# A change to a kernel

A Trainium2 kernel in Tile for eight cores. Each change is traced through the code before it is run; then its result is given, and at the end why.

## The inputs

From the reference program:

~~~python
kernel_name = 'mk_sandwich_d1_jaxref_r4_ffcc90'
~~~

The reference program's inputs, by name, type and shape, before any split over the cores:

~~~text
L0_attn_x: bfloat16 [4, 512, 512]
L0_attn_wq: bfloat16 [2048, 512]
L0_attn_wk: bfloat16 [512, 512]
L0_attn_wv: bfloat16 [512, 512]
L0_attn_wo: bfloat16 [512, 2048]
L0_attn_q_norm_w: bfloat16 [2048]
L0_attn_k_norm_w: bfloat16 [512]
L0_ffn_gate_w: bfloat16 [1408, 512]
L0_ffn_up_w: bfloat16 [1408, 512]
L0_ffn_down_w: bfloat16 [512, 1408]
L0_ffn_gate_s: bfloat16 [1408]
L0_ffn_up_s: bfloat16 [1408]
L0_ffn_down_s: bfloat16 [512]
~~~

## The kernel

This version passes the check below.

~~~python
import numpy as np
import concourse.bass as bass
import concourse.tile as tile
from concourse import mybir
from concourse.kernels.custom_comms.operand import get_peer_info
from concourse.bass_isa import ReduceOp
from concourse.libnrt import ArmIdentity
from concourse.masks import make_identity
BF = mybir.dt.bfloat16
F32 = mybir.dt.float32
ALU = mybir.AluOpType
ACT = mybir.ActivationFunctionType
ENG = mybir.EngineType
AX = mybir.AxisListType
GROUPS = [list(range(8))]
JS = ("core_a", "core_b")
ALL = ("core_a", "core_b", "hbm")
NH = 32
ND = 4
REDOERS = (ENG.PE, ENG.DVE, ENG.Activation, ENG.Pool)
NV = NH - ND
VC = 66
LOW, HIGH, HIGH_SUM = float(np.exp(-42.0)), float(np.exp(30.0)), float(np.exp(32.0))
def decay_tables():
    s = np.arange(128)[:, None, None]
    off = np.array([0, 128, 256])[None, :, None]
    slope = (2.0 ** (-0.25 * np.arange(ND, NH)))[None, None, :]
    return np.exp(slope * (s - off - 64.0)).astype(np.float32)
def input_shard_spec():
    return {
        "L0_attn_x": (JS, None, None),
        "L0_attn_wq": (JS, "hbm"),
        "L0_attn_wk": (JS, "hbm"),
        "L0_attn_wv": (JS, "hbm"),
        "L0_attn_wo": ("hbm", JS),
        "L0_ffn_gate_w": (ALL, None),
        "L0_ffn_up_w": (ALL, None),
        "L0_ffn_gate_s": (ALL,),
        "L0_ffn_up_s": (ALL,),
        "L0_ffn_down_w": (ALL, None),
        "L0_ffn_down_s": (ALL,),
    }
class Serial:
    def __init__(self, nc, sem):
        self.sem, self.count, self.last = sem, 0, None
        self.vector, self.scalar, self.gpsimd, self.tensor = (
            SerialEngine(self, e) for e in (nc.vector, nc.scalar, nc.gpsimd, nc.tensor))
    def finish(self, end):
        self.vector.engine.wait_ge(self.sem, self.count)
        self.vector.engine.sem_inc(end, 1)
class SerialEngine:
    def __init__(self, serial, engine):
        self.serial, self.engine = serial, engine
    def __getattr__(self, name):
        op, s, e = getattr(self.engine, name), self.serial, self.engine
        def issue(*args, **kw):
            if s.count and (s.last is not e or e is s.gpsimd.engine):
                e.wait_ge(s.sem, s.count)
            op(*args, **kw).then_inc(s.sem, 1)
            s.count += 1
            s.last = e
        return issue
class Scratch:
    def __init__(self, tiles):
        self.tiles, self.turn = tiles, {}
    def tile(self, shape, dtype, name, tag=None, bufs=1):
        ring = self.tiles[tag or name]
        n = self.turn[tag or name] = self.turn.get(tag or name, -1) + 1
        return ring[n % len(ring)]
def kernel(tc, ins, outs):
    with (
        tc.sbuf_pool(name="const", bufs=1) as cp,
        tc.sbuf_pool(name="work", bufs=4) as wp,
        tc.psum_pool(name="ps", bufs=4) as pp,
        tc.manual_schedule(),
    ):
        body(tc, ins, outs, cp, wp, pp)
def body(tc, ins, outs, cp, wp, pp):
    nc = tc.nc
    out = outs[0]
    X = ins["L0_attn_x"]
    par = nc.sync.partition_id() % 2
    def bank(dtype=F32, cols=512, tag="s"):
        return pp.tile([128, cols], dtype, name="ps" + tag, tag=tag, bufs=4 if tag == "s" else 2)
    ident = cp.tile([128, 128], BF, name="ident")
    make_identity(nc, ident[:])
    ones = cp.tile([128, 128], BF, name="ones")
    nc.vector.memset(ones[:], 1.0)
    junk_in = cp.tile([128, 512], BF, name="junk_in", tag="junk")
    nc.vector.memset(junk_in[:], 0.0)
    mhalf = cp.tile([128, 4], F32, name="mhalf")
    nc.vector.memset(mhalf[:], -0.5)
    blk = cp.tile([128, 2], BF, name="blk")
    nc.vector.memset(blk[:], 0.0)
    for h in range(2):
        nc.vector.memset(blk[64 * h:64 * h + 64, h:h + 1], 1.0)
    wk_n = cp.tile([128, 256], BF, name="wk_n")
    nc.scalar.dma_start(out=wk_n[:], in_=ins["L0_attn_wk"][:, :])
    xs = cp.tile([128, 4, 512], BF, name="xs")
    nc.sync.dma_start(
        out=xs[:, 0:2, :],
        in_=X[0, bass.ds((1 - par) * 128, 256), :].rearrange("(t p) d -> p t d", p=128))
    nc.sync.dma_start(out=xs[:, 2, :], in_=X[0, bass.ds((3 - par) * 128, 128), :])
    nc.sync.dma_start(out=xs[:, 3, :], in_=X[0, bass.ds(par * 128, 128), :])
    wq_n = cp.tile([128, 4, 256], BF, name="wq_n")
    wq_v = ins["L0_attn_wq"].rearrange("(h r d) m -> h d r m", h=2, r=4)
    for h in range(2):
        nc.scalar.dma_start(out=wq_n[64 * h:64 * h + 64], in_=wq_v[h])
    wv_n = cp.tile([128, 256], BF, name="wv_n")
    nc.scalar.dma_start(out=wv_n[:], in_=ins["L0_attn_wv"][:, :])
    ftab = nc.inline_tensor(decay_tables(), name="decays")
    fac = cp.tile([128, 3, NV], F32, name="fac")
    nc.sync.dma_start(out=fac[:], in_=ftab[:, :, :])
    warm = cp.tile([128, 1], F32, name="warm")
    nc.scalar.activation(warm[:], mhalf[:, 0:1], ACT.Exp)
    qn = cp.tile([32, 2, 64], BF, name="qn")
    kn = cp.tile([8, 2, 64], BF, name="kn")
    nc.sync.dma_start(
        out=qn[:], in_=ins["L0_attn_q_norm_w"].rearrange("(h o d) -> h o d", o=1, d=64)
        .to_broadcast([32, 2, 64]))
    nc.sync.dma_start(
        out=kn[:], in_=ins["L0_attn_k_norm_w"].rearrange("(h o d) -> h o d", o=1, d=64)
        .to_broadcast([8, 2, 64]))
    table = nc.inline_tensor(
        np.stack([np.zeros((128, 1)), np.ones((128, 1))]).astype(np.float32), name="parity")
    flag = cp.tile([128, 1], F32, name="flag")
    wo_n = cp.tile([128, 2, 512], BF, name="wo_n")
    gun = [cp.tile([88, 2, 512], BF, name=f"{nm}n") for nm in ("gate", "up")]
    sbc = [cp.tile([128, 176], BF, name=f"{nm}c") for nm in ("gate", "up")]
    dn = cp.tile([64, 1408], BF, name="dn", tag="dn")
    dc = cp.tile([128, 64], BF, name="dc")
    def late_loads(after):
        first = nc.sync.dma_start(
            out=wo_n[:], in_=ins["L0_attn_wo"].rearrange("(t p) c -> p t c", p=128))
        tc.add_manual_dep(
            first.ins, after.ins.name,
            mybir.DependencyInfo(mybir.DependencyClass.Sync, mybir.DependencyReason.DATA),
            reason="loads behind the gather")
        nc.sync.dma_start(
            out=flag[:], in_=table[bass.ds(par, 1), :, :].rearrange("a p o -> (a p) o"))
        for i, nm in enumerate(("gate", "up")):
            nc.sync.dma_start(
                out=gun[i][:], in_=ins[f"L0_ffn_{nm}_w"].rearrange("(t p) d -> p t d", t=2))
            nc.sync.dma_start(
                out=sbc[i][:],
                in_=ins[f"L0_ffn_{nm}_s"].rearrange("(o p) -> o p", o=1).to_broadcast([128, 176]))
        nc.sync.dma_start(out=dn[:], in_=ins["L0_ffn_down_w"][:, :])
        nc.sync.dma_start(
            out=dc[:], in_=ins["L0_ffn_down_s"].rearrange("(o p) -> o p", o=1).to_broadcast([128, 64]))
    sk = cp.tile([128, 256], BF, name="sk")
    sq = cp.tile([128, 1024], BF, name="sq")
    sv = cp.tile([128, 256], BF, name="sv")
    so = cp.tile([128, 1024], BF, name="so")
    sgu = cp.tile([128, 8, 176], BF, name="sgu")
    sd = cp.tile([128, 704], BF, name="sd")
    gk = cp.tile([128, 8, 256], BF, name="gk", tag="gk")
    gq = cp.tile([128, 8, 1024], BF, name="gq", tag="gq")
    gv = cp.tile([128, 8, 256], BF, name="gv", tag="gv")
    go = cp.tile([128, 8, 1024], BF, name="go")
    ggu = cp.tile([128, 8, 8, 176], BF, name="ggu")
    gd = cp.tile([128, 8, 704], BF, name="gd")
    st1 = cp.tile([128, 4, 6], F32, name="st1")
    mv1 = cp.tile([128, 4, 2], F32, name="mv1")
    sm1 = cp.tile([128, 1], F32, name="sm1")
    nm1 = cp.tile([128, 4], F32, name="nm1")
    hT = cp.tile([128, 4, 512], BF, name="hT")
    rs1 = cp.tile([128, 4], F32, name="rs1")
    ev1 = cp.tile([128, 4], F32, name="ev1")
    kraw = cp.tile([128, 4, 512], BF, name="kraw", tag="D")
    kT = cp.tile([128, 4, 512], BF, name="kT")
    ksq = cp.tile([128, 4, 512], BF, name="ksq", tag="C")
    rk = cp.tile([128, 4], F32, name="rk")
    V = [cp.tile([128, 8, VC], BF, name=f"V{i}") for i in range(5)]
    for i in range(4):
        nc.gpsimd.memset(V[i][:, :, 64:VC], 1.0)
    dist = cp.tile([128, 3, 128], F32, name="dist")
    nc.gpsimd.iota(dist[:], [[128, 3], [1, 128]], base=0, channel_multiplier=-1,
                   allow_small_or_imprecise_dtypes=True)
    nc.gpsimd.affine_select(out=dist[:], in_=dist[:], pattern=[[128, 3], [1, 128]], base=0,
                            channel_multiplier=-1, compare_op=ALU.is_ge, fill=1.0e6)
    nc.gpsimd.affine_select(out=dist[:], in_=dist[:], pattern=[[-128, 3], [-1, 128]], base=256,
                            channel_multiplier=1, compare_op=ALU.is_ge, fill=1.0e6)
    dec = cp.tile([128, 3, ND, 128], BF, name="dec")
    frep = cp.tile([128, 3, NV, VC], BF, name="frep", tag="frep")
    nc.gpsimd.memset(frep[:, :, :, 65:VC], 1.0)
    rcs = cp.tile([128, 2, 8, 4, 2], F32, name="rcs")
    acc = cp.tile([128, 8], F32, name="acc")
    wcol = cp.tile([128, 4, 4], F32, name="wcol")
    knt = cp.tile([128, 8], F32, name="knt")
    pieces = [(gk, sk), (gq, sq), (gv, sv), (go, so), (ggu, sgu), (gd, sd)]
    with tc.collective(
        replica_groups=GROUPS, shared_outs=[g[:] for g, _ in pieces], sems=len(pieces)
    ) as cc:
        def gather(n):
            g, src = pieces[n]
            cc.remote_dma_broadcast_einops(
                g[:], src[:], remote_sem=cc.sems[n],
                repeat="R p k f -> S p k R f" if g is ggu else "R p f -> S p R f")
            cc.wait_inc(cc.sems[n], 16, acquire=[g[:]])
        def transposes(blocks, tag="s"):
            pt = bank(BF, 1024, tag=tag)
            for o, src in blocks:
                p, n = src.shape[0], src.shape[1]
                nc.tensor.transpose(pt[0:n, o:o + p], src, ident[0:p, 0:p])
            return pt
        def spread_factors(u, q):
            sl = slice(7 * q, 7 * q + 7)
            nc.gpsimd.tensor_copy(frep[:, u, sl, 0:65], fac[:, u, sl].unsqueeze(2).to_broadcast([128, 7, 65]))
        pt = transposes([(128 * k, wk_n[:, 128 * k:128 * k + 128]) for k in range(2)])
        nc.vector.tensor_copy(sk[:], pt[:, 0:256])
        gather(0)
        for k in range(2):
            pt = transposes([(128 * r, wq_n[:, r, 128 * k:128 * k + 128]) for r in range(4)])
            if k == 0:
                nc.vector.tensor_copy(sq[:, 0:512], pt[:, 0:512])
            else:
                nc.scalar.copy(sq[:, 512:1024], pt[:, 0:512])
        gather(1)
        svp = transposes([(128 * k, wv_n[:, 128 * k:128 * k + 128]) for k in range(2)], tag="f")
        for q in range(4):
            spread_factors(0, q)
        hn = [wp.tile([128, 512], BF, name="hn", bufs=4) for _ in range(4)]
        def bn(i):
            nc.vector.bn_stats(st1[:, i, :], xs[:, i, :])
        def ag(i):
            nc.vector.bn_aggr(mv1[:, i, :], st1[:, i, :])
        def neg(i):
            nc.vector.tensor_scalar(nm1[:, i:i + 1], mv1[:, i, 0:1], -1.0, None, op0=ALU.mult)
        def centre(i):
            nc.scalar.activation(hn[i][:], xs[:, i, :], ACT.Identity, bias=nm1[:, i:i + 1])
        def flip(i):
            pt = transposes([(128 * k, hn[i][:, 128 * k:128 * k + 128]) for k in range(4)])
            nc.vector.tensor_copy(hT[:, :, 128 * i:128 * i + 128],
                                  pt[:, 0:512].rearrange("p (k t) -> p k t", k=4))
        junk = bank(tag="O")
        def heat(n):
            for _ in range(n):
                nc.tensor.matmul(junk[:], lhsT=ones[:], rhs=junk_in[:], start=True, stop=True)
        heat(5)
        bn(0)
        bn(1)
        ag(0)
        neg(0)
        bn(2)
        ag(1)
        neg(1)
        ag(2)
        nc.scalar.activation(hn[3][:], xs[:, 3, :], ACT.Copy, accum_out=sm1[:])
        centre(0)
        nc.vector.tensor_scalar(hn[2][:], xs[:, 2, :], mv1[:, 2, 0:1], None, op0=ALU.subtract)
        nc.vector.tensor_scalar(nm1[:, 3:4], sm1[:], 1.0 / 512, None, op0=ALU.mult)
        nc.vector.tensor_scalar(hn[3][:], xs[:, 3, :], nm1[:, 3:4], None, op0=ALU.subtract)
        centre(1)
        flip(0)
        heat(1)
        flip(2)
        flip(3)
        flip(1)
        late_loads(nc.scalar.copy(sv[:], svp[:, 0:256]))
        gather(2)
        bn(3)
        ag(3)
        nc.vector.tensor_scalar(rs1[:], mv1[:, :, 1], 1e-5, None, op0=ALU.add)
        nc.vector.tensor_scalar(ev1[:], rs1[:], 1e-6, None, op0=ALU.mult)
        for q in range(4):
            spread_factors(1, q)
        nc.gpsimd.tensor_tensor(rs1[:], rs1[:], mhalf[:], op=ALU.pow)
        for j in range(4):
            ps = bank()
            for kt in range(4):
                nc.tensor.matmul(
                    ps[:], lhsT=gk[:, 2 * j + kt // 2, 128 * (kt % 2):128 * (kt % 2) + 128],
                    rhs=hT[:, kt, :], start=kt == 0, stop=kt == 3)
            nc.scalar.activation(ksq[:, j, :], ps[:], ACT.Square)
            nc.scalar.activation(dec[:, 0:3, j, :], dist[:], ACT.Exp, scale=-(2.0 ** (-0.25 * j)))
            nc.vector.tensor_copy(kraw[:, j, :], ps[:])
        def rsqrt(dst, scale, eps):
            nc.vector.scalar_tensor_tensor(dst, dst, scale, eps, op0=ALU.mult, op1=ALU.add)
            nc.gpsimd.tensor_tensor(dst, dst, mhalf[:, 0:dst.shape[1]], op=ALU.pow)
        def k_sums():
            hk = bank(tag="O")
            for t in range(4):
                for j in range(4):
                    c = (t * 4 + j) * 2
                    nc.tensor.matmul(hk[:, c:c + 2], lhsT=ksq[:, j, 128 * t:128 * t + 128],
                                     rhs=blk[:], start=True, stop=True)
            nc.vector.reduce_sum(rk[:], hk[:, 0:32].rearrange("p (t c) -> p t c", t=4), axis=AX.X)
            rsqrt(rk[:], 1.0 / 512, ev1[:])
        pt = bank(BF, 1024, tag="O")
        nc.tensor.transpose(pt[:, 0:32], qn[:].rearrange("h i d -> h (i d)"), ident[0:32, 0:32])
        nc.tensor.transpose(pt[:, 32:40], kn[:].rearrange("h i d -> h (i d)"), ident[0:8, 0:8])
        nc.vector.tensor_scalar(knt[:], pt[:, 32:40], 0.125, None, op0=ALU.mult)
        for h in range(2):
            sl = slice(64 * h, 64 * h + 64)
            qv = pt[sl, 0:32].rearrange("p (j h r) -> p j h r", j=4, h=2)[:, :, h, :]
            kv = knt[sl].rearrange("p (j h) -> p j h", h=2)[:, :, h:h + 1].to_broadcast([64, 4, 4])
            nc.vector.tensor_tensor(wcol[sl], qv, kv, op=ALU.mult)
        qT = [[None] * 4 for _ in range(2)]
        qsq, qw, rqs, hss = [None] * 2, [None] * 2, [None] * 2, [None] * 2
        for qt in range(2):
            qsq[qt] = [cp.tile([128, 512], BF, name=f"qsq{qt}{j}", tag=f"qsq{j}") for j in range(4)]
            qw[qt] = [cp.tile([128, 512], BF, name=f"qw{qt}{j}", tag=f"qw{j}") for j in range(4)]
        qps = {}
        def q_mm(qt, j, r0, r1, tag="f"):
            if r0 == 0:
                qps[qt, j] = bank(tag=tag)
            ps = qps[qt, j]
            for r in range(r0, r1):
                for kt in range(4):
                    o = ((kt % 2) * 4 + r) * 128
                    nc.tensor.matmul(
                        ps[:, 128 * r:128 * r + 128], lhsT=gq[:, 2 * j + kt // 2, o:o + 128],
                        rhs=hT[:, kt, 256 + 128 * qt:384 + 128 * qt], start=kt == 0, stop=kt == 3)
        def q_evac(qt, j):
            ps = qps[qt, j]
            nc.scalar.activation(qsq[qt][j][:], ps[:], ACT.Square)
            nc.vector.tensor_tensor(
                qw[qt][j][:].rearrange("p (r t) -> p r t", r=4), ps[:].rearrange("p (r t) -> p r t", r=4),
                wcol[:, j, :].unsqueeze(2).to_broadcast([128, 4, 128]), op=ALU.mult)
        def q_sums(qt, tag):
            hs = bank(tag=tag)
            for j in range(4):
                for r in range(4):
                    c = (4 * j + r) * 2
                    nc.tensor.matmul(hs[:, c:c + 2], lhsT=qsq[qt][j][:, 128 * r:128 * r + 128],
                                     rhs=blk[:], start=True, stop=True)
            rq = cp.tile([128, 1], F32, name=f"rq{qt}")
            nc.vector.reduce_sum(rq[:], hs[:, 0:32], axis=AX.X)
            rsqrt(rq[:], 1.0 / 2048, ev1[:, 2 + qt:3 + qt])
            rqs[qt] = rq
        def diag(cols, nm):
            n = len(cols)
            dg = cp.tile([128, n, 128], BF, name=f"dg{nm}", tag=f"dg{n}")
            for t, c in enumerate(cols):
                nc.vector.tensor_scalar(dg[:, t, :], ident[:], c, None, op0=ALU.mult)
            return dg
        def spread(dg, nm, tag, copy):
            n = dg.shape[1]
            sp = bank(tag=tag)
            nc.tensor.matmul(sp[:, 0:128 * n], lhsT=ones[:], rhs=dg[:].rearrange("p t c -> p (t c)"),
                             start=True, stop=True)
            b = cp.tile([128, n, 128], BF, name=f"sp{nm}", tag=f"sp{n}")
            copy(b[:].rearrange("p t c -> p (t c)"), sp[:, 0:128 * n])
            return b
        rqb = {}
        def q_spread(qt, tag):
            rqb[qt] = spread(diag([rqs[qt][:]], f"q{qt}"), f"q{qt}", tag, nc.vector.tensor_copy)
        def q_scale(qt, j):
            t = qT[qt][j] = cp.tile([128, 512], BF, name=f"qT{qt}{j}")
            nc.vector.tensor_tensor(
                t[:].rearrange("p (r t) -> p r t", r=4),
                qw[qt][j][:].rearrange("p (r t) -> p r t", r=4),
                rqb[qt][:].to_broadcast([128, 4, 128]), op=ALU.mult)
        gv_v = gv[:].rearrange("p (j x) f -> p j x f", x=2)
        vps = {}
        def v_mm(i, k0, k1, tag="f"):
            if k0 == 0:
                vps[i] = bank(tag=tag)
            for kt in range(k0, k1):
                nc.tensor.matmul(
                    vps[i][:], lhsT=hT[:, kt, 128 * i:128 * i + 128],
                    rhs=gv_v[:, :, kt // 2, 128 * (kt % 2):128 * (kt % 2) + 128],
                    start=kt == 0, stop=kt == 3)
        def v_evac(i):
            nc.scalar.activation(V[i][:, :, 0:64], vps[i][:].rearrange("p (g d) -> p g d", g=8),
                                 ACT.Copy, scale=rs1[:, i:i + 1])
        vd = {}
        for slot, u in ((0, 2), (1, 1), (2, 0), (3, 0), (4, 1)):
            vd[slot] = cp.tile([128, NV, VC], BF, name=f"vd{slot}")
        def v_decay(slot, u, j):
            g0, g1 = max(2 * j, ND // 4), 2 * j + 2
            sl = slice(4 * g0 - ND, 4 * g1 - ND)
            eng = nc.gpsimd if u == 1 else nc.vector
            eng.tensor_tensor(
                vd[slot][:, sl].rearrange("p (g r) d -> p g r d", r=4),
                V[slot][:, g0:g1, :].unsqueeze(2).to_broadcast([128, g1 - g0, 4, VC]),
                frep[:, u, sl].rearrange("p (g r) d -> p g r d", r=4), op=ALU.mult)
        def send_wo(t):
            pt = transposes([(256 * r + 128 * t, wo_n[:, t, 128 * r:128 * r + 128]) for r in range(4)], tag="O")
            nc.scalar.copy(
                so[:].rearrange("p (r t f) -> p r t f", r=4, t=2)[:, :, t, :],
                pt[:, 0:1024].rearrange("p (r t f) -> p r t f", r=4, t=2)[:, :, t, :])
            if t == 1:
                gather(3)
        def send_gu(i):
                pt = transposes([(k * 176 + 88 * t, gun[i][:, t, 128 * k:128 * k + 128])
                                 for t in range(2) for k in range(4)], tag="f")
                pv = pt[:, 0:704].rearrange("p (k f) -> p k f", k=4)
                sb = sbc[i][:].unsqueeze(1).to_broadcast([128, 4, 176])
                nc.vector.tensor_tensor(sgu[:, 4 * i:4 * i + 4, :], pv, sb, op=ALU.mult)
                if i == 1:
                    gather(4)
        def send_d():
            pt = transposes([(64 * m, dn[:, 128 * m:128 * m + 128]) for m in range(11)], tag="f")
            nc.vector.tensor_tensor(
                sd[:].rearrange("p (m f) -> p m f", m=11), pt[:, 0:704].rearrange("p (m f) -> p m f", m=11),
                dc[:].unsqueeze(1).to_broadcast([128, 11, 64]), op=ALU.mult)
            gather(5)
        def k_scale(j):
            nc.vector.tensor_tensor(kT[:, j, :], kraw[:, j, :], rkb.rearrange("p t c -> p (t c)"), op=ALU.mult)
        def v_flag():
            nc.vector.tensor_scalar(V[4][:], V[0][:], flag[:], None, op0=ALU.mult)
        q_mm(1, 0, 0, 4)
        q_evac(1, 0)
        k_sums()
        q_mm(1, 1, 0, 4)
        q_evac(1, 1)
        q_mm(1, 2, 0, 4, "s")
        dgk = diag([rk[:, t:t + 1] for t in range(4)], "k")
        q_evac(1, 2)
        q_mm(1, 3, 0, 4, "s")
        q_evac(1, 3)
        rkb = spread(dgk, "k", "O", nc.scalar.copy)[:]
        v_mm(3, 0, 4)
        for q in range(4):
            spread_factors(2, q)
        q_sums(1, "O")
        v_mm(0, 0, 4)
        k_scale(0)
        k_scale(1)
        v_evac(3)
        send_wo(0)
        q_spread(1, "O")
        send_wo(1)
        q_scale(1, 0)
        v_evac(0)
        q_scale(1, 1)
        UNITS = (((0, 2), (2, 0), (1, 1)), ((3, 0), (4, 1)))
        a_t = [cp.tile([128, 2048], BF, name=f"a{qt}", tag=("gv", "gk")[qt]) for qt in range(2)]
        aT = [cp.tile([128, 16, 128], BF, name=f"aT{qt}", tag=("D", "aT")[qt]) for qt in range(2)]
        pairs = [(qt, j, n) for qt in (1, 0) for j in range(4) for n in range(len(UNITS[qt]))]
        sps, probs = {}, {}
        def scores(k):
            qt, j, n = pairs[k]
            slot = UNITS[qt][n][0] % 4
            sps[k] = []
            for h in range(2):
                sl = slice(64 * h, 64 * h + 64)
                ps = bank()
                nc.tensor.matmul(ps[:], lhsT=kT[sl, j, 128 * slot:128 * slot + 128],
                                 rhs=qT[qt][j][sl, :], start=True, stop=True)
                sps[k].append(ps)
        def exps(k):
            qt, j, n = pairs[k]
            u = UNITS[qt][n][1]
            for h in range(2):
                g = 2 * j + h
                p = wp.tile([128, 512], BF, name="p", bufs=12)
                if g == 0:
                    i = 3 * qt + n
                    nc.scalar.activation(p[:], sps[k][h][:], ACT.Exp, accum_out=acc[:, i:i + 1])
                else:
                    nc.scalar.activation(p[:], sps[k][h][:], ACT.Exp)
                if 4 * g < ND:
                    nc.vector.tensor_tensor(
                        p[:], p[:], dec[:, u, 4 * g:4 * g + 4, :].rearrange("p r t -> p (r t)"), op=ALU.mult)
                elif u in (0, 2):
                    sgn = 1 if u == 0 else -1
                    pv = p[:].rearrange("p (r t) -> p r t", r=4)
                    nc.gpsimd.affine_select(
                        out=pv, in_=pv, pattern=[[0, 4], [sgn, 128]], base=0,
                        channel_multiplier=-sgn, compare_op=ALU.is_ge, fill=0.0)
                probs[qt, j, n, h] = p
        def pv(qt, j):
            for h in range(2):
                g = 2 * j + h
                O = bank(tag="O")
                for r in range(4):
                    for n, (slot, u) in enumerate(UNITS[qt]):
                        head = 4 * g + r
                        rhs = V[slot][:, g, :] if head < ND else vd[slot][:, head - ND, :]
                        nc.tensor.matmul(
                            O[:, VC * r:VC * r + VC], lhsT=probs[qt, j, n, h][:, 128 * r:128 * r + 128],
                            rhs=rhs, start=n == 0, stop=n == len(UNITS[qt]) - 1)
                Ov = O[:, 0:4 * VC].rearrange("p (r c) -> p r c", c=VC)
                nc.vector.reciprocal(rcs[:, qt, g], Ov[:, :, 64:VC])
                nc.vector.tensor_tensor(
                    a_t[qt][:, 256 * g:256 * g + 256].rearrange("p (r d) -> p r d", r=4),
                    Ov[:, :, 0:64], rcs[:, qt, g, :, 0:1].to_broadcast([128, 4, 64]), op=ALU.mult)
        def flip_a(qt, j):
            pt = transposes([(128 * i, a_t[qt][:, 512 * j + 128 * i:512 * j + 128 * i + 128])
                             for i in range(4)], tag="f")
            nc.vector.tensor_copy(aT[qt][:, 4 * j:4 * j + 4, :],
                                  pt[:, 0:512].rearrange("p (i t) -> p i t", i=4))
        go_v = go[:].rearrange("p s (r f) -> p s r f", r=4)
        ggu_v = ggu[:].rearrange("p k s f -> p k (s f)")
        x1 = cp.tile([128, 2, 512], F32, name="x1", tag="C")
        hd = cp.tile([128, 2, 11, 128], BF, name="hd", tag="frep")
        h2T = [cp.tile([128, 4, 128], BF, name=f"h2T{qt}") for qt in range(2)]
        ys = {}
        def norm_stats(src, nm):
            st = cp.tile([128, 6], F32, name=f"st{nm}")
            mv = cp.tile([128, 2], F32, name=f"mv{nm}")
            sc = cp.tile([128, 2], F32, name=f"sc{nm}")
            nc.vector.bn_stats(st[:], src)
            nc.vector.bn_aggr(mv[:], st[:])
            nc.vector.tensor_scalar(sc[:, 1:2], mv[:, 1:2], 1e-5, None, op0=ALU.add)
            nc.gpsimd.tensor_tensor(sc[:, 1:2], sc[:, 1:2], mhalf[:, 0:1], op=ALU.pow)
            return mv, sc
        def centred(src, mv, sc):
            nc.vector.tensor_scalar(sc[:, 0:1], mv[:, 0:1], -1.0, None, op0=ALU.mult)
            t = wp.tile([128, 512], F32, name="t", bufs=2)
            nc.scalar.activation(t[:], src, ACT.Identity, bias=sc[:, 0:1])
            return t
        def scaled_add(dst, t, sc, add):
            nc.vector.scalar_tensor_tensor(dst, t[:], sc[:, 1:2], add, op0=ALU.mult, op1=ALU.add)
        def proj_mm(qt, i0, i1, tag):
            if i0 == 0:
                ys[qt] = bank(tag=tag)
            for i in range(i0, i1):
                nc.tensor.matmul(ys[qt][:], lhsT=aT[qt][:, i, :],
                                 rhs=go_v[:, 2 * (i // 4):2 * (i // 4) + 2, i % 4, :],
                                 start=i == 0, stop=i == 15)
        norm, h2s, dgs = {}, {}, {}
        def proj_stats(qt, b=""):
            norm[qt] = norm_stats(ys[qt][:], f"2{qt}{b}")
        def proj_centre(qt):
            norm[qt] = centred(ys[qt][:], *norm[qt]), norm[qt][1]
        def proj_add(qt, b=""):
            h2s[qt] = cp.tile([128, 512], BF, name=f"h2{qt}{b}", tag=f"qsq{qt}")
            scaled_add(h2s[qt][:], *norm[qt], hn[2 + qt][:])
            norm[qt] = norm_stats(h2s[qt][:], f"3{qt}{b}")
        def proj_diag(qt, b=""):
            dgs[qt] = cp.tile([128, 128], BF, name=f"dh{qt}{b}", tag=f"dh{qt}")
            nc.vector.tensor_scalar(dgs[qt][:], ident[:], norm[qt][1][:, 1:2], None, op0=ALU.mult)
        def proj_flip(qt, tag="s"):
            pt = bank(tag=tag)
            for k in range(4):
                nc.tensor.matmul(pt[:, 128 * k:128 * k + 128], lhsT=h2s[qt][:, 128 * k:128 * k + 128],
                                 rhs=dgs[qt][:], start=True, stop=True)
            pv = pt[:].rearrange("p (k t) -> p k t", k=4)
            nc.scalar.copy(h2T[qt][:, 0:2], pv[:, 0:2])
            nc.vector.tensor_copy(h2T[qt][:, 2:4], pv[:, 2:4])
        def residual(qt):
            nc.scalar.activation(x1[:, qt, :], h2s[qt][:], ACT.Identity, bias=mv1[:, 2 + qt, 0:1])
        gps = {}
        def gate_up_mm(qt, m0, tag="s"):
            n = min(2, 11 - m0)
            ps = gps[qt, m0] = bank(tag=tag)
            for gu in range(2):
                for e in range(n):
                    for k in range(4):
                        o = (2 * gu + e) * 128
                        nc.tensor.matmul(
                            ps[:, o:o + 128],
                            lhsT=ggu_v[:, 4 * gu + k, 128 * (m0 + e):128 * (m0 + e) + 128],
                            rhs=h2T[qt][:, k, :], start=k == 0, stop=k == 3)
        def gate_up_act(qt, m0):
            n = min(2, 11 - m0)
            ps = gps[qt, m0]
            th = wp.tile([128, 256], F32, name="th", bufs=3)
            c = 128 * n
            nc.scalar.activation(th[:, 0:c], ps[:, 0:c], ACT.Silu)
            nc.vector.tensor_tensor(
                hd[:, qt, m0:m0 + n, :].rearrange("p m t -> p (m t)"), th[:, 0:c],
                ps[:, 256:256 + c], op=ALU.mult)
        def gate_up(qt, m0, tag="s"):
            gate_up_mm(qt, m0, tag)
            gate_up_act(qt, m0)
        def down_mm(qt, m0=0, m1=11, tag="O"):
            if m0 == 0:
                ys[qt] = bank(tag=tag)
            for m in range(m0, m1):
                nc.tensor.matmul(ys[qt][:], lhsT=hd[:, qt, m, :],
                                 rhs=gd[:, :, 64 * m:64 * m + 64], start=m == 0, stop=m == 10)
        def final_norm(qt, b=""):
            mv, sc = norm_stats(ys[qt][:], f"4{qt}{b}")
            t = centred(ys[qt][:], mv, sc)
            scaled_add(gq[:, 0, 512 * qt:512 * qt + 512], t, sc, x1[:, qt, :])
        cnt = cp.tile([128, 3], F32, name="cnt")
        cntb = cp.tile([128, 3], BF, name="cntb")
        tot = cp.tile([1, 1], F32, name="tot")
        fl = cp.tile([1, 1], mybir.dt.int32, name="fl")
        okt = cp.tile([128, 64], F32, name="okt", tag="junk")
        counts = []
        def check_sums():
            sums = rcs[:].rearrange("p q g r c -> p (q g r) c")
            for i, (src, limit, op) in enumerate((
                    (sums[:, :, 0], 1.0 / LOW, ALU.is_le), (sums[:, :, 1], 1.0 / HIGH, ALU.is_ge),
                    (acc[:, 0:5], HIGH_SUM, ALU.is_le))):
                nc.vector.tensor_scalar(okt[:, 0:src.shape[1]], src, limit, None, op0=op, op1=ALU.add,
                                        accum_out=cnt[:, i:i + 1])
            nc.vector.tensor_copy(cntb[:], cnt[:])
        def count_mm():
            counts.append(bank(tag="f"))
            nc.tensor.matmul(counts[0][0:1, 0:3], lhsT=ones[:, 0:1], rhs=cntb[:], start=True, stop=True)
        def count_sums():
            ps = counts[0]
            nc.vector.reduce_sum(tot[:], ps[0:1, 0:3], axis=AX.X)
            nc.vector.tensor_scalar(fl[:], tot[:], 128.0 * (64 + 64 + 5) - 0.5, None, op0=ALU.is_lt)
        def penalties():
            nc.gpsimd.affine_select(out=dist[:, 0], in_=dist[:, 0], pattern=[[1, 128]], base=0,
                                    channel_multiplier=-1, compare_op=ALU.is_ge, fill=1.0e30)
            nc.gpsimd.affine_select(out=dist[:, 2], in_=dist[:, 2], pattern=[[-1, 128]], base=0,
                                    channel_multiplier=1, compare_op=ALU.is_ge, fill=1.0e30)
            for u in range(3):
                for r in range(4):
                    nc.gpsimd.tensor_scalar(far[u][:, 128 * r:128 * r + 128], dist[:, u], 2.0 ** (-0.25 * r),
                                            None, op0=ALU.mult)
        def attend(qt):
            if qt == 1:
                gone = wp.tile([128, 1], F32, name="gone", bufs=1)
                nc.vector.tensor_scalar(gone[:], flag[:], -1.0e30, 1.0e30, op0=ALU.mult, op1=ALU.add)
                nc.vector.tensor_scalar(far[1], far[1], gone[:], None, op0=ALU.add)
            vx = {}
            for n, (slot, u) in enumerate(UNITS[qt]):
                vx[n] = vd[slot][:].rearrange("p a b -> p (a b)")[:, 0:1024].rearrange("p (g d) -> p g d", g=8)
                nc.gpsimd.memset(vx[n][:, :, 64:128], 1.0)
            for n, (slot, u) in enumerate(UNITS[qt]):
                nc.scalar.copy(vx[n][:, :, 0:64], V[slot % 4][:, :, 0:64])
            mx = wp.tile([128, 512], F32, name="th", bufs=3)
            for g in range(8):
                j, sl = g // 2, slice(64 * (g % 2), 64 * (g % 2) + 64)
                ps = {}
                units = list(enumerate(UNITS[qt]))
                for part in (units[0:2], units[2:3]):
                    for n, (slot, u) in part:
                        ps[n] = bank(tag="f")
                        nc.tensor.matmul(ps[n][:], lhsT=kT[sl, j, 128 * (slot % 4):128 * (slot % 4) + 128],
                                         rhs=qT[qt][j][sl, :], start=True, stop=True)
                    for n, (slot, u) in part:
                        nc.vector.scalar_tensor_tensor(sc[n], far[u], -(2.0 ** -g), ps[n][:],
                                                       op0=ALU.mult, op1=ALU.add)
                nc.vector.tensor_tensor(mx[:], sc[0], sc[1], op=ALU.max)
                if len(units) == 3:
                    nc.vector.tensor_tensor(mx[:], mx[:], sc[2], op=ALU.max)
                nc.gpsimd.partition_all_reduce(mx[:], mx[:], 128, ReduceOp.max)
                for n, _ in units:
                    nc.vector.tensor_tensor(sc[n], sc[n], mx[:], op=ALU.subtract)
                p = [wp.tile([128, 512], BF, name="p", bufs=12) for _ in units]
                for n, _ in units:
                    nc.scalar.activation(p[n][:], sc[n], ACT.Exp)
                O = bank(tag="f")
                for n, _ in units:
                    nc.tensor.matmul(O[:], lhsT=vx[n][:, g, :], rhs=p[n][:], start=n == 0, stop=n == len(units) - 1)
                nc.vector.reciprocal(mx[0:64, :], O[64:128, :])
                for h in range(2):
                    nc.vector.tensor_tensor(
                        aT[qt][64 * h:64 * h + 64, 2 * g:2 * g + 2, :],
                        O[0:64, :].rearrange("p (a h t) -> p h a t", a=2, h=2)[:, h],
                        mx[0:64, :].rearrange("p (a h t) -> p h a t", a=2, h=2)[:, h], op=ALU.mult)
        def regate(qt, last):
            for c in range(0, last, 4):
                w = 128 * min(4, last - c)
                ps = [bank(tag="f") for _ in range(2)]
                for gu in range(2):
                    for k in range(4):
                        nc.tensor.matmul(ps[gu][:, 0:w], lhsT=h2T[qt][:, k, :],
                                         rhs=ggu_v[:, 4 * gu + k, 128 * c:128 * c + w], start=k == 0, stop=k == 3)
                th = wp.tile([128, 512], F32, name="th", bufs=3)
                hr = wp.tile([128, 512], BF, name="p", bufs=12)
                nc.scalar.activation(th[:, 0:w], ps[0][:, 0:w], ACT.Silu)
                nc.vector.tensor_tensor(hr[:, 0:w], th[:, 0:w], ps[1][:, 0:w], op=ALU.mult)
                pt = transposes([(o, hr[:, o:o + 128]) for o in range(0, w, 128)], tag="f")
                nc.vector.tensor_copy(hd[:, qt, c:c + w // 128, :].rearrange("p m t -> p (m t)"), pt[:, 0:w])
        halves = [a_t[q][:].bitcast(F32)[:, 512 * i:512 * i + 512] for q, i in ((0, 0), (0, 1), (1, 0), (1, 1))]
        far, sc = halves[0:3], halves[3:4]
        def redo():
            nonlocal nc, cp, wp, pp
            kept = nc, cp, wp, pp
            f32, bf = F32, BF
            small = {f"{nm}{k}{qt}b": [cp.tile([128, w], F32, name=f"{nm}{k}{qt}b")]
                     for nm, w in (("st", 6), ("mv", 2), ("sc", 2)) for k in (2, 3) for qt in (0, 1)}
            tiles = Scratch(dict(
                small,
                t=[wp.tile([128, 512], F32, name="t", bufs=2) for _ in range(2)],
                p=[wp.tile([128, 512], BF, name="p", bufs=12) for _ in range(3)],
                th=[cp.tile([128, 512], F32, name="redo_th")],
                gone=[wp.tile([128, 1], F32, name="gone", bufs=1)],
                qsq0=[h2s[0]], qsq1=[h2s[1]], dh1=[dgs[1]], sc30b=[norm[0][1]]))
            banks = [bank(tag="f") for _ in range(2)]
            turn = [0]
            class Banks:
                def tile(self, shape, dtype, name, tag, bufs):
                    turn[0] += 1
                    b = banks[turn[0] % 2]
                    return b if dtype == F32 else b[:].bitcast(BF)
            sem, end = tc.alloc_semaphore("redo"), tc.alloc_semaphore("redone")
            with tc.If(bad != 0, label="redo"):
                done = {}
                with tc.tile_critical(name="redo", done=done):
                    sc.extend(t[:] for t in tiles.tiles["t"])
                    nc, cp, wp, pp = Serial(nc, sem), tiles, tiles, Banks()
                    redo_body()
                    used = [t for ring in tiles.tiles.values() for t in ring] + banks + V[:4] + list(vd.values()) + a_t + aT + h2T[1:]
                    used += qT[0] + qT[1] + hn[2:] + [kT, flag, go, ggu, mhalf, ident, hd, dist]
                    done[sem, nc.count] = []
                    nc.finish(end)
                    done[end, 1] = [t[:] for t in used]
            nc, cp, wp, pp = kept
        def redo_body():
            penalties()
            for qt in (0, 1):
                attend(qt)
                proj_mm(qt, 0, 16, "f")
                proj_stats(qt, "b")
                proj_centre(qt)
                proj_add(qt, "b")
            proj_diag(1, "b")
            proj_flip(1, "f")
            regate(1, 6)
        vd1 = lambda qt, j, n: (lambda: v_decay(*UNITS[qt][n], j))
        call = lambda f, *a: (lambda: f(*a))
        fill = {
            0: [call(q_scale, 1, 2), call(q_scale, 1, 3), call(v_flag), vd1(1, 0, 0), vd1(1, 0, 1),
                call(q_mm, 0, 0, 0, 4), call(q_evac, 0, 0)],
            1: [vd1(1, 1, 1), call(q_mm, 0, 1, 0, 4), call(q_evac, 0, 1), call(k_scale, 2), vd1(1, 1, 0)],
            2: [call(q_mm, 0, 2, 0, 4), call(q_evac, 0, 2), call(pv, 1, 0)],
            3: [vd1(1, 2, 1), call(q_mm, 0, 3, 0, 4), call(q_evac, 0, 3), call(k_scale, 3), call(flip_a, 1, 0),
                vd1(1, 2, 0)],
            4: [call(q_sums, 0, "O"), call(v_mm, 1, 0, 4), call(v_evac, 1), call(pv, 1, 1)],
            5: [vd1(1, 3, 1), call(v_mm, 2, 0, 4), call(v_evac, 2), call(q_spread, 0, "O"), call(flip_a, 1, 1),
                call(q_scale, 0, 0), vd1(1, 3, 0)],
            6: [call(send_gu, 0), call(pv, 1, 2), call(q_scale, 0, 1)],
            7: [call(send_gu, 1), vd1(0, 0, 2), call(flip_a, 1, 2), call(q_scale, 0, 2)],
            8: [call(pv, 1, 3), vd1(0, 0, 0), vd1(0, 0, 1), call(q_scale, 0, 3), call(proj_mm, 1, 0, 2, "f")],
            9: [vd1(0, 1, 2), call(proj_mm, 1, 2, 5, "f")],
            10: [call(flip_a, 1, 3), vd1(0, 1, 0), vd1(0, 1, 1), call(proj_mm, 1, 5, 7, "f")],
            11: [call(proj_mm, 1, 7, 8, "f"), call(pv, 0, 0)],
            12: [vd1(0, 2, 2), vd1(0, 2, 1), call(proj_mm, 1, 8, 10, "f")],
            13: [call(flip_a, 0, 0), call(proj_mm, 1, 10, 12, "f"), call(send_d)],
            14: [vd1(0, 2, 0), call(proj_mm, 1, 12, 13, "f"), call(pv, 0, 1), vd1(0, 3, 1)],
            15: [vd1(0, 3, 2), call(proj_mm, 1, 13, 15, "f"), vd1(0, 3, 0)],
            16: [call(flip_a, 0, 1), call(proj_mm, 1, 15, 16, "f"), call(proj_stats, 1)],
            17: [call(proj_centre, 1), call(pv, 0, 2)],
            18: [call(proj_add, 1), call(proj_mm, 0, 0, 3, "f")],
            19: [call(proj_mm, 0, 3, 8, "f"), call(flip_a, 0, 2), call(proj_diag, 1)],
        }
        scores(0)
        for k in range(len(pairs)):
            if k + 1 < len(pairs):
                scores(k + 1)
            exps(k)
            for f in fill[k]:
                f()
        nc.scalar.activation(warm[:], mhalf[:, 0:1], ACT.Silu)
        pv(0, 3)
        proj_flip(1)
        proj_mm(0, 8, 12, "f")
        flip_a(0, 3)
        check_sums()
        gate_up(1, 0)
        proj_mm(0, 12, 16, "f")
        count_mm()
        proj_stats(0)
        count_sums()
        gate_up_mm(1, 2)
        proj_centre(0)
        gate_up_act(1, 2)
        gate_up_mm(1, 4)
        proj_add(0)
        gate_up_act(1, 4)
        bad = nc.values_load(fl[0:1, 0:1], engines=REDOERS, min_val=0,
                             max_val=1, skip_runtime_bounds_check_because="a comparison writes 0 or 1")
        redo()
        gate_up(1, 6)
        gate_up(1, 8)
        proj_diag(0)
        gate_up(1, 10)
        down_mm(1, 0, 6)
        proj_flip(0)
        down_mm(1, 6, 11)
        residual(1)
        residual(0)
        gate_up(0, 0)
        gate_up(0, 2)
        final_norm(1)
    where = {}
    for n in range(128):
        arm = ArmIdentity(n, n=128)
        where[arm.logical] = arm.pa
    with tc.collective(replica_groups=GROUPS, shared_outs=[gq[:]], sems=2) as cc:
        def finish(qt):
            cols = slice(512 * qt, 512 * qt + 512)
            for arm in tc.SwitchCoreId([ENG.Pool], n=128):
                r = arm.logical % 8
                if r == 0:
                    if qt == 1:
                        cc.wait_entry_barrier(synchronizes=[gq[:]])
                    engines = sum(
                        bin(get_peer_info(where[arm.logical + q], arm.pa).peer_dma_mask).count("1")
                        for q in range(1, 8))
                    cc.wait_inc(cc.sems[qt], engines, acquire=[gq[:, 1:8, cols]])
                else:
                    peer = get_peer_info(arm.pa, where[arm.logical - r])
                    cc.remote_dma(
                        gq[:, r, cols], gq[:, 0, cols], remote_sem=cc.sems[qt], pid=peer.peer_pid,
                        routing_id=peer.peer_routing_id, dma_engine_mask=peer.peer_dma_mask)
            src = gq[:].rearrange("p (j x) f -> p j x f", x=2)
            for x in range(2):
                row = (3 - x) * 128 if qt == 0 else x * 128
                eng = nc.sync if x == 0 or qt == 1 else nc.scalar
                eng.dma_start(out=out[:, row:row + 128, :].rearrange("j p f -> p j f"),
                              in_=src[:, :, x, cols])
        finish(1)
        for m0 in (4, 6, 8, 10):
            gate_up(0, m0)
        down_mm(0)
        final_norm(0)
        finish(0)
~~~

## The check

Each version is built for the chip and then run in the instruction-level simulator with its race detector on. The run must end, and the outputs must be finite and agree with the reference within bounds. A version can fail by a data race, a semaphore race, a deadlock, NaN or inf, wrong values, a read of memory that it has not written, or a refusal by the build. The simulator fills memory that was never written with NaN and refuses most reads of bytes that still belong to an earlier tile. Tile gives a tile its slot at its first write; tiles of one tag take their slots in the order in which the code first writes them, while other ready work may be reordered; a deadlock over slots is found when the kernel is built. The race detector takes semaphore waits and drains, with what follows from them, as order. Queue order serves between TensorE's matmuls and transposes, except in the row-tile case below; on another engine it does not order a compute instruction's write after an earlier compute instruction's read, whatever the distance. It also counts as data races, when nothing orders them, two engines on one PSUM bank and 32-partition quadrant, reads included; two matmuls from different row tiles of one tiling mode into one bank and quadrant; and two Pool instructions in which different Q7 cores both read or both write the same 16 partitions, the cores being counted from each operand's start partition. A wait on an engine's compute instruction covers its earlier compute instructions. Most reads of SBUF or PSUM bytes last written under another tensor's name are refused, padding included.

## Change 1, to the kernel above

~~~diff
--- before.py
+++ after.py
@@ -587,7 +587,7 @@
         def count_sums():
             ps = counts[0]
             nc.vector.reduce_sum(tot[:], ps[0:1, 0:3], axis=AX.X)
-            nc.vector.tensor_scalar(fl[:], tot[:], 128.0 * (64 + 64 + 5) - 0.5, None, op0=ALU.is_lt)
+            nc.vector.tensor_scalar(fl[:], tot[:], 128.0 * (64 + 64 + 5) + 0.5, None, op0=ALU.is_lt)
         def penalties():
             nc.gpsimd.affine_select(out=dist[:, 0], in_=dist[:, 0], pattern=[[1, 128]], base=0,
                                     channel_multiplier=-1, compare_op=ALU.is_ge, fill=1.0e30)
~~~

### Trace

1. One hunk, in `count_sums`: the immediate of the `is_lt` that writes `fl` goes from `- 0.5` to `+ 0.5`. It touches `fl` [1,1] int32, read by `values_load` into `bad`, which steers `tc.If(bad != 0, label="redo")`. No shape, tag, bank or semaphore is altered.

2. Numbers. `check_sums` counts 64 + 64 + 5 comparisons per partition, and the ones-matmul sums 128 partitions: `tot` is at most 128·133 = 17024. Before, the limit was 17023.5, so a full count gave 0. Now it is 17024.5, exact in fp32, and 17024 < 17024.5 gives 1. Every core takes the redo on every input; 1 stays inside `max_val=1`. The question becomes whether the redo runs cleanly and computes the same result.

3. Order inside. `issue` waits for `s.count` whenever the engine changes, and always on Pool. One semaphore gets +1 per instruction, and a wait for the full count can be met only by all earlier increments, so no substitute increment exists. Pool pairs are always separated, which answers the Q7-core hazard the Trainium skill gives for consecutive Pool instructions (GPSIMD Engine Reference).

4. Same-engine runs have no wait; does one write what an earlier instruction of that run read? VectorE, qt=0: `stt sc[0], sc[1]`, then matmul, then `stt sc[2]`, two `max` into `mx`. The previous reader of `mx` (the `aT` multiply at g−1) is behind a TensorE wait and a VectorE wait. The subtractions follow Pool's all-reduce. `reciprocal` into `mx[0:64]` follows ScalarE and TensorE. For qt=1 the run is sc[0], sc[1], max: no reversal either. ScalarE runs write `vx` or different `p` tiles, read only by TensorE. The norm chains alternate VectorE, Pool, VectorE, ScalarE. No write after read lacks a wait.

5. PSUM. Two banks rotate. At qt=0, g: ps0, ps1, ps2 on ps0's bank, O on ps1's; each reuse follows a TensorE wait for VectorE. Odd g uses rows 64–127, even g rows 0–63; waits separate consecutive g. In `regate`, `pt` takes ps[0]'s bank after Silu and multiply have ended. ScalarE and VectorE in `proj_flip` are serialized.

6. Bytes. `far` and `sc[0]` are the four 512-column fp32 views of `a_t`, whose last `flip_a(0,3)` precedes. Three `far` halves are fully written by `penalties`. `vx` is 1024 of 28·66 = 1848 elements: memset fills columns 64–127, `copy` fills 0–63. `sc[1:3]`, `redo_th` and `p` are written before read. Names match the rings: `st20b` through `sc31b`, `h20b` by tag `qsq0`, `dh1b` by tag `dh1`.

7. Values. `dist` becomes 1e30 where u=0 has t<s or u=2 has s<t. The scores get −2^−g·2^(−r/4)·distance, the same slope as `decay_tables`. qt=0 goes first with `far[1]` intact; then `gone` is 1e30 for flag 0 and exactly 0 for flag 1, matching `V[4] = V[0]*flag`. Each column has a valid key, so the maximum is finite; masked entries exponentiate to 0, and sums are at least 1. No infinity arises: 1e30 fits fp32.

8. Layout. O rows 0–63 are V-weighted, 64–127 the sum. Head 4g+r with r=2a+h goes to `aT` rows 64h, block 2g+a; `flip_a` puts column 256g+64r at the same place. The vector multiplies have one PSUM input and one SBUF input, allowed by the Trainium skill (PSUM page).

9. What follows. Chunks 0–5 of `hd` for qt=1 were made before the redo; `regate(1, 6)` remakes them in widths 512 and 256 after `proj_flip` renewed `h2T[1]`. Chunks 6–10 are computed later. For qt=0, `h2s[0]` is rewritten in place, and `sc30b` is the original `norm[0][1]`, so the later `proj_diag(0)` and `residual` take consistent values.

10. Exit. `finish` waits for the full count and raises `end`; `done[end, 1]` lists all rings, banks, `hd`, `aT`, `h2T[1:]`, `go`, `ggu`, `ident`. Each later toucher (`gate_up`, `final_norm`'s `t`, `residual`) meets a listed tile. How `tile_critical` waits at entry is not printed; its dependencies are tracked by Tile.

11. Weighing. The fallback now always runs, costing time, but it recomputes the same quantity. The riskiest access is `mx`, written by `reciprocal` after the subtractions read it; the intervening ScalarE/TensorE waits close it. A pass is expected, with residual doubt over a rarely taken branch.

Verdict before the run: it passes the check (chance of passing: 83 in 100).

### Result

The version failed with a data race.

~~~text
concourse.bass_interp.WorkerRaceCondition: Worker process crashed during simulation: 1 (exit code 1), 2 (exit code 1), 4 (exit code 1), 8 (exit code 1)
Worker 1 raised bass_rust.RaceCondition: Single-core race (core 0)
READ(redo_th_1337) without proper synchronization with prior op WRITE(redo_th_1337) which is DVE instruction #160, but this READ is only synchronized with DVE instructions through #158.
Prior Instruction I-1395 : DVE TensorTensor out=[dt.float32@redo_th_1337_set:[[512, 128], [1, 512]]] in=[dt.float32@a1_523_set+512:[[1024, 128], [1, 512]], dt.float32@t_1332_set:[[512, 128], [1, 512]]] op=AluOpType.max  update:S[redo]++1 layer=timed_kernel
Current Instruction I-1396 : DVE TensorTensor out=[dt.float32@redo_th_1337_set:[[512, 128], [1, 512]]] in=[dt.float32@redo_th_1337_set:[[512, 128], [1, 512]], dt.float32@t_1333_set:[[512, 128], [1, 512]]] op=AluOpType.max  update:S[redo]++1 layer=timed_kernel
Prior Instruction Traceback:
File "kernel.py", line 77, in kernel
body(tc, ins, outs, cp, wp, pp)
File "kernel.py", line 755, in body
redo()
File "kernel.py", line 684, in redo
redo_body()
File "kernel.py", line 694, in redo_body
attend(qt)
File "kernel.py", line 624, in attend
nc.vector.tensor_tensor(mx[:], sc[0], sc[1], op=ALU.max)
File "kernel.py", line 59, in issue
op(*args, **kw).then_inc(s.sem, 1)
Current Instruction Traceback:
File "kernel.py", line 77, in kernel
body(tc, ins, outs, cp, wp, pp)
~~~

## Trying a fix

The READ of redo_th by I-1396 is covered only through DVE instruction #158, while I-1395, DVE #160, wrote it. In attend(0), stt sc[0] and sc[1] end at #158; the ps[2] matmul waits for them. VectorE waits for that matmul before stt sc[2], #159. The two max instructions follow with no wait: #160 writes mx, the next reads mx, and also sc[2]. issue waits only on an engine change or on Pool. The changed `+ 0.5` limit gives fl = 1 for the full 17024 and exposes this run. A repair must order each same-engine dependence. Waiting for the count before every instruction, in issue, also covers bn_stats to bn_aggr to tensor_scalar, and gone to far[1]; a wait at mx alone leaves them open.

~~~diff
--- before.py
+++ after.py
@@ -55,5 +55,5 @@
         op, s, e = getattr(self.engine, name), self.serial, self.engine
         def issue(*args, **kw):
-            if s.count and (s.last is not e or e is s.gpsimd.engine):
+            if s.count:
                 e.wait_ge(s.sem, s.count)
             op(*args, **kw).then_inc(s.sem, 1)
~~~

Each instruction of the redo now waits for all earlier increments of the one semaphore, so #160 is complete before its reader, as are all other pairs inside. Every increment precedes the wait that counts it, so no cycle arises; tiles, banks and counts stay as they were. The remaining risk is a fault that the early stop hid: a tile missing from the exit list, a value in the fallback, or a read of unwritten bytes. The listed names look complete, so a pass is more likely. Chance of passing: 79 in 100.

The patched version passed the check.

The run confirms that waits inside the redo clear the reported race and that the check finds no fault left with them in place; it was not run on a chip. The patch cures the fault but adds more order than needed: consecutive TensorE instructions, which queue order already serves here, and independent neighbours on VectorE and ScalarE now wait too. The other pairs named in the cause were never run without their waits, so their need is not proven by a run.

## Why change 1 failed

A read of what the same VectorE queue has just written needs a wait that covers the write, directly or through other waits, or an explicit drain between them; queue order does not supply it. The rule comes from the message and the Trainium skill's VectorE page: the DRAIN does not make a same-engine read-after-write safe, with stale reads measured on trn2 when consecutive instructions have no semaphore. The cases measured there are a [P,1] operand and the tail of a tile; whether this whole-tile fp32 pair reads stale data on a chip was not run.

Before the change no wait protected these lines. The old limit did: a full count gave 0, so `tc.If(bad != 0, label="redo")` was not entered and the missing waits stayed out of sight.

The trace in hindsight. Step 4 went wrong. It asked only "does one write what an earlier instruction of that run read?", and closed with "No write after read lacks a wait". Read-after-write between neighbours on VectorE was never tested, though the step itself lists the run "sc[0], sc[1], max".

The step also misses that the first max reads `sc[1]`: in `attend(0)` the wait for the third score's matmul covers it, but in `attend(1)`, with two units, the max directly follows the write of `sc[1]`.

"The norm chains alternate VectorE, Pool, VectorE, ScalarE" is false too: `norm_stats` issues three dependent VectorE instructions in a row before its Pool instruction. The step also passes over the `reciprocal` that writes `mx[0:64]` and the `aT` multiply that reads it, and over `gone` and its reader.

Step 2 was right that the branch is always taken, and the pass bears out that the redo's values agree with the reference; step 11 named `mx`, but for the wrong pair.

To carry over. When a change makes a rarely taken, hand-synchronized branch run, check each run of instructions on one engine other than TensorE with no wait between them for read-after-write as well as write-after-read, since queue order alone covers neither.
